# A change to a kernel

A Trainium2 kernel in raw Bass. Each change is traced through the code before it is run; then its result is given, and at the end why.

## The inputs

From the reference program:

~~~python
kernel_name = 'mk_sandwich_d1_jaxref_r4_d1c13b'
_drawn_inputs = setup_inputs
def setup_inputs(seed: int=0):
    np.random.seed(seed)
    _w = jnp.asarray
    def _L0_attn_setup():
        import jax, jax.numpy as jnp
        import numpy as np
        EMBED_DIM = 512
        NUM_HEADS = 16
        HEAD_DIM = EMBED_DIM // NUM_HEADS
        WINDOW = 128
        THETA = 10000.0
        def _rope_cos_sin(seq_len, dim, dtype):
            inv_freq = 1.0 / THETA ** (jnp.arange(0, dim, 2, dtype=jnp.float32) / dim)
            t = jnp.arange(seq_len, dtype=jnp.float32)
            angles = t[:, None] * inv_freq[None, :]
            angles = jnp.repeat(angles, 2, axis=-1)
            return (jnp.cos(angles).astype(dtype), jnp.sin(angles).astype(dtype))
        def _rotate_half(x):
            x2 = x.reshape(*x.shape[:-1], x.shape[-1] // 2, 2)
            rot = jnp.stack([-x2[..., 1], x2[..., 0]], axis=-1)
            return rot.reshape(x.shape)
        key = jax.random.key(seed)
        k1, k2, k3, k4 = jax.random.split(key, 4)
        x = jax.random.normal(k1, (2, 512, EMBED_DIM), dtype=jnp.float32)
        scale = 1.0 / np.sqrt(EMBED_DIM)
        W_qkv = jax.random.normal(k2, (EMBED_DIM, 3 * EMBED_DIM), dtype=jnp.float32) * scale
        W_out = jax.random.normal(k3, (EMBED_DIM, EMBED_DIM), dtype=jnp.float32) * scale
        b_out = jax.random.normal(k4, (EMBED_DIM,), dtype=jnp.float32) * 0.01
        return {'x': x, 'W_qkv': W_qkv, 'W_out': W_out, 'b_out': b_out}
    _L0_attn_in = _L0_attn_setup()
    def _L0_ffn_setup():
        import jax, jax.numpy as jnp
        import numpy as np
        D_MODEL = 512
        D_EXPERT = 2048
        EPS = 1e-08
        def ternary_quant(w):
            scale = jnp.mean(jnp.abs(w)) + EPS
            q = jnp.clip(jnp.round(w / scale), -1.0, 1.0) * scale
            return w + jax.lax.stop_gradient(q - w)
        key = jax.random.key(seed)
        k_x, k_up, k_gate, k_down = jax.random.split(key, 4)
        std_in = 1.0 / np.sqrt(D_MODEL)
        std_exp = 1.0 / np.sqrt(D_EXPERT)
        return {'x': jax.random.normal(k_x, (4, 512, D_MODEL), dtype=jnp.float32), 'W_up': jax.random.normal(k_up, (D_EXPERT, D_MODEL), dtype=jnp.float32) * std_in, 'W_gate': jax.random.normal(k_gate, (D_EXPERT, D_MODEL), dtype=jnp.float32) * std_in, 'W_down': jax.random.normal(k_down, (D_MODEL, D_EXPERT), dtype=jnp.float32) * std_exp}
    _L0_ffn_in = _L0_ffn_setup()
    _d = {'L0_attn_x': _L0_attn_in['x'], 'L0_attn_W_qkv': _L0_attn_in['W_qkv'], 'L0_attn_W_out': _L0_attn_in['W_out'], 'L0_attn_b_out': _L0_attn_in['b_out'], 'L0_ffn_W_up': _L0_ffn_in['W_up'], 'L0_ffn_W_gate': _L0_ffn_in['W_gate'], 'L0_ffn_W_down': _L0_ffn_in['W_down']}
    _x0 = _d['L0_attn_x']
    _d['L0_attn_x'] = jax.random.normal(jax.random.fold_in(jax.random.key(seed), 1), (2, 2048, 512), dtype=_x0.dtype)
    del _x0
    return _d
def setup_inputs(seed=0):
    import zlib
    import numpy as np
    out = dict(_drawn_inputs(seed))
    spreads = {}
    factors = {}
    for name, (base, spread) in spreads.items():
        noise = np.random.default_rng([zlib.crc32(name.encode()), seed]).standard_normal(out[name].shape)
        drawn = base * np.exp(spread * noise) if base else spread * noise
        out[name] = jnp.asarray(drawn.astype(out[name].dtype))
    for name, factor in factors.items():
        out[name] = (out[name] * factor).astype(out[name].dtype)
    return out
~~~

## The kernel

This version passes the check below. Parts that the changes do not touch are left out, as marked.

~~~python
from contextlib import ExitStack
import numpy as np
import concourse.bass as bass
from concourse import mybir
P = 128
F32 = mybir.dt.float32
F16 = mybir.dt.float16
I32 = mybir.dt.int32
ALU = mybir.AluOpType
ACT = mybir.ActivationFunctionType
AX = mybir.AxisListType
D = 512
H = 16
HD = D // H
WINDOW = P
F = 2048
BATCH, SEQ = 2, 2048
TOK = BATCH * SEQ
MT = 512
NM = TOK // MT
TT = MT // P
# ... lines 22 to 27 stand in the diff
QKV_SCALE = 32.0
P_SCALE = 2.0 ** 14
XN_SCALE = 2.0 ** 10
H_SCALE = 2.0 ** -3
# ... lines 32 to 45 stand in the diff
    [("Y", 1, (1, 2))],
    [("Y", 1, (3,)), ("Q", 3, (0,))],
    [("Q", 3, (1, 2, 3))],
    [("K", 3, (0, 1))],
    [("K", 3, (2, 3))],
    [("V", 3, (0, 1, 2))],
    [("V", 3, (3,)), ("Y", 2, (0, 1))],
# ... lines 53 to 67 left out
BEFORE = ([("T", k) for k in range(DC)]
          + [("Q", 0), ("K", 0), ("V", 0), ("Q", 1), ("K", 1)])
AFTER = [("OT", 3)] + [("Y", t) for t in range(TT)]
# ... lines 71 to 75 left out
class Plan:
    def __init__(self, of_previous, of_next):
# ... lines 78 to 82 left out
        self.jobs = []
        self.ends = [[] for _ in self.steps]
        for step in self.steps:
            for kind, idx, _ in step:
                if (kind, idx) not in self.jobs:
                    self.jobs.append((kind, idx))
        for job in self.jobs:
# ... lines 90 to 102 stand in the diff
    if isinstance(value, int) and value <= 0:
        return
    engine.wait_ge(semaphore, value)
def worked_out(engine, *values):
    return [v if isinstance(v, int) else engine.snap(engine.to_reg(v)) for v in values]
def settled(engine, semaphore):
    engine.wait_ge(semaphore, 1)
def layer(nc, x, w_qkv, w_out, b_out, w_up, w_gate, w_down, cos_t, sin_t, bands, ident_in, out):
    with ExitStack() as whole:
        X = whole.enter_context(nc.sbuf_tensor("X", [P, NM * TT, D], F32))
        ident = whole.enter_context(nc.sbuf_tensor("ident", [P, P], F32))
        minus_half = whole.enter_context(nc.sbuf_tensor("minus_half", [P, TT], F32))
        weights = whole.enter_context(nc.sbuf_tensor("weights", [P, D * F // P], F32))
        w_up_in = whole.enter_context(nc.semaphore("w_up_in"))
        partial = whole.enter_context(nc.sbuf_tensor("partial", [P, 3, PARTS], F32))
# ... lines 118 to 120 left out
def attention(nc, X, ident, minus_half, weights, w_up_in, w_up, partial,
              x, w_qkv, w_out, b_out, cos_t, sin_t, bands, ident_in):
    with ExitStack() as ctx:
        def sb(name, shape, dt=F32):
            return ctx.enter_context(nc.sbuf_tensor(name, shape, dt))
        def ps(name):
            return ctx.enter_context(nc.psum_tensor(name, [P, 512], F32))
        def sem(name):
            return ctx.enter_context(nc.semaphore(name))
# ... lines 130 to 132 left out
        cosT = sb("cosT", [P, MT])
        sinT = sb("sinT", [P, MT])
        band = sb("band", [P, 2 * P])
        band0 = sb("band0", [P, 2 * P])
# ... lines 137 to 148 left out
        split = sb("split", [P, 2, 2, MT], F16)
        Qp = sb("Qp", [P, 2, 4, MT], F16)
        Kp = sb("Kp", [P, 2, 4, MT], F16)
        Kc = sb("Kc", [P, H, P], F16)
        Vp = sb("Vp", [P, 2, TT, 4, 2 * HD], F16)
# ... lines 154 to 164 stand in the diff
        wmax, wmax_all, p2, p2_inv, p2_sq = (sb(n, [P, 1]) for n in ("wmax", "wmax_all", "p2", "p2_inv", "p2_sq"))
        wmax_parts = sb("wmax_parts", [P, 3])
        p2_bits = sb("p2_bits", [P, 1], I32)
# ... lines 168 to 183 stand in the diff
        cos_done, swap_done, v_hi_done, v_lo_done = (
            sem("cos_done"), sem("swap_done"), sem("v_hi_done"), sem("v_lo_done"))
        xnT_done, oT_done, y_copied = sem("xnT_done"), sem("oT_done"), sem("y_copied")
        sin_done, rot_done, r_hi_done, r_lo_done = sem("sin_done"), sem("rot_done"), sem("r_hi_done"), sem("r_lo_done")
        k_carried, v_carried = sem("k_carried"), sem("v_carried")
        x_stats, x_mv, x_var, x_rstd, xn_done = sem("x_stats"), sem("x_mv"), sem("x_var"), sem("x_rstd"), sem("xn_done")
        y_stats, y_mv, y_var, y_rstd = sem("y_stats"), sem("y_mv"), sem("y_var"), sem("y_rstd")
        z_done, x1_done = sem("z_done"), sem("x1_done")
        def emptied(engine, job, i):
            kind, idx = job
            i = tile_of(job, i)
            if kind in ("Q", "K"):
                at_least(engine, swap_done, 2 * (i * NG + idx) + (1 if kind == "Q" else 2))
            elif kind == "V":
                at_least(engine, v_lo_done, i * NG + idx + 1)
            elif kind == "OT":
                at_least(engine, oT_done, i * NG + idx + 1)
            elif kind == "T":
                at_least(engine, xnT_done, i * DC + idx + 1)
            elif kind == "Y":
                at_least(engine, y_copied, i * TT + idx + 1)
        block = ctx.enter_context(nc.Block())
        @block.sync
        def _(sp):
            x_tiles = x.rearrange("b (n p) d -> p (b n) d", p=P)
            sp.dma_start(X[:, 0:TT, :], x_tiles[:, 0:TT, :]).then_inc(x0_in, 16)
            sp.dma_start(ident[:], ident_in).then_inc(const_in, 16)
            for part in range(3):
                sp.dma_start(W[:, part], w_qkv[part].rearrange("(c p) n -> p c n", p=P)).then_inc(w_in[part], 16)
            sp.dma_start(band[:], bands[1]).then_inc(const_in, 16)
            sp.dma_start(cosT[:], cos_t[0]).then_inc(table_in, 16)
            sp.dma_start(sinT[:], sin_t[0]).then_inc(table_in, 16)
            sp.dma_start(band0[:], bands[0]).then_inc(band0_in, 16)
            sp.dma_start(X[:, TT:2 * TT, :], x_tiles[:, TT:2 * TT, :]).then_inc(x1_in, 16)
# ... lines 218 to 265 stand in the diff
            macro_tile(NM - 1, LAST)
        @block.gpsimd
        def _(pool):
            pool.memset(minus_half[:], -0.5).then_inc(set_up, 1)
# ... lines 270 to 272 left out
            def rstd_of_x(i):
                moments = worked_out(pool, TT * (i + 1))[0]
                settled(pool, set_up)
                pool.wait_ge(x_mv, moments)
                pool.tensor_scalar(var_x[:], mv_x[:, :, 1], EPS, None, ALU.add).then_inc(x_var, 1)
                pool.wait_ge(x_var, i + 1)
                pool.tensor_tensor(rstd_x[:], var_x[:], minus_half[:], ALU.pow).then_inc(x_rstd, 1)
            def rstd_of_y(i, t):
                n = i * TT + t + 1
                moments = worked_out(pool, n)[0]
                settled(pool, set_up)
                pool.wait_ge(y_mv, moments)
                pool.tensor_scalar(var_y[:, t:t + 1], mv_y[:, t, 1:2], EPS, None, ALU.add).then_inc(y_var, 1)
                pool.wait_ge(y_var, n)
                pool.tensor_tensor(rstd_y[:, t:t + 1], var_y[:, t:t + 1], minus_half[:, t:t + 1],
                                   ALU.pow).then_inc(y_rstd, 1)
            def rotate(i, g):
                n = 2 * (i * NG + g)
                def times_sin(a):
                    pool.wait_ge(swap_done, n + a + 1)
                    pool.tensor_tensor(swp[:, a, :], swp[:, a, :], sinT[:], ALU.mult).then_inc(sin_done, 1)
                def add(a):
                    pool.wait_ge(cos_done, n + a + 1)
                    pool.wait_ge(sin_done, n + a + 1)
                    pool.tensor_tensor(rot[:, a, :], rot[:, a, :], swp[:, a, :], ALU.add).then_inc(rot_done, 1)
                def low(a):
                    pool.wait_ge(r_hi_done, n + a + 1)
                    pool.tensor_tensor(split[:, a, 1], rot[:, a, :], split[:, a, 0], ALU.subtract).then_inc(r_lo_done, 1)
                times_sin(0)
                add(0)
                times_sin(1)
                low(0)
                add(1)
                low(1)
            def residual(i, t):
                pool.wait_ge(z_done, TT * i + t + 1)
                row = X[:, bass.ds(i * TT + t, 1), :]
                pool.tensor_tensor(row, row, y_sb[:, t:t + 1, :], ALU.add).then_inc(x1_done, 1)
            def macro_tile(i, plan):
                for g in range(NG):
                    if plan is not LAST and g == 1:
                        rstd_of_x(i + 1)
                    if plan is not FIRST:
                        rstd_of_y(i - 1, g)
                    if g < 2:
                        rotate(i, g + 2)
                    elif plan is not LAST:
                        rotate(i + 1, g - 2)
                    if plan is not FIRST:
                        residual(i - 1, g)
            rstd_of_x(0)
            pool.wait_ge(wmax_done, 1)
            pool.partition_all_reduce(wmax_all[:], wmax[:], P, bass.bass_isa.ReduceOp.max).then_inc(wmax_spread, 1)
            rotate(0, 0)
            rotate(0, 1)
            macro_tile(0, FIRST)
            with pool.Fori(1, NM - 1) as i:
                macro_tile(i, MIDDLE)
            macro_tile(NM - 1, LAST)
# ... lines 332 to 336 left out
        def _(act):
            def empty(job, i, number, bank):
                kind, g = job
                n = tile_of(job, i) * NG + g
                if kind == "V":
                    act.wait_ge(job_full, number + 1)
                    at_least(act, av_done, (n - 1) * STEPS)
                    at_least(act, v_carried, n - 1)
                    nc.scalar.activation(Vp[:, g % 2, :, :, 0:HD],
                                         J_ps[bank][:].rearrange("p (t h d) -> p t h d", t=TT, h=4),
                                         ACT.Copy).then_inc(v_hi_done, 1)
                elif kind == "OT":
                    act.wait_ge(job_full, number + 1)
                    nc.scalar.activation(oT[:, g, :], J_ps[bank][:], ACT.Copy).then_inc(oT_done, 1)
                elif kind == "T":
                    act.wait_ge(job_full, number + 1)
                    nc.scalar.activation(xnT[:, g, :], J_ps[bank][:], ACT.Identity,
                                         scale=w_scale[:]).then_inc(xnT_done, 1)
            def rotated_high(job, i):
                kind, g = job
                a = "QK".index(kind)
                n = tile_of(job, i) * NG + g
                act.wait_ge(rot_done, 2 * n + a + 1)
                at_least(act, (q_spilled, k_spilled)[a], 16 * n)
                nc.scalar.activation(split[:, a, 0], rot[:, a, :], ACT.Copy).then_inc(r_hi_done, 1)
# ... lines 362 to 379 stand in the diff
                    if u + 1 < UNITS or plan is not LAST:
                        exp(i, u + 1)
                    for job in plan.ends[u]:
                        n = plan.jobs.index(job)
                        empty(job, i, jobs_before(plan, i) + n, bank_of(plan, n))
                    p_high(i, u)
                    if u >= 2:
                        rotations = [(job, i) for job in plan.ends[u - 2]]
                    else:
                        rotations = [(job, i - 1) for job in MIDDLE.ends[u - 2]] if plan is not FIRST else []
                    for job, of in rotations:
                        if job[0] in ("Q", "K"):
# ... lines 392 to 398 stand in the diff
            rotated_high(("Q", 1), -1)
            rotated_high(("K", 1), -1)
            exp(0, 0)
            macro_tile(0, FIRST)
            with act.Fori(1, NM - 1) as i:
# ... lines 404 to 411 stand in the diff
                at = k // 2 * part
                nc.scalar.activation(unused[k % 2][:, at:at + part], weights[:, k * part:(k + 1) * part], ACT.Abs,
                                     accum_out=partial[:, 0, k:k + 1])
        @block.vector
        def _(dve):
            def layer_norm_stats(i, t):
                x_row = X[:, bass.ds(i * TT + t, 1), :]
# ... lines 419 to 425 left out
            def layer_norm(i, t):
                dve.wait_ge(x_rstd, i + 1)
                x_row = X[:, bass.ds(i * TT + t, 1), :]
                nc.vector.tensor_scalar(xn[:, t:t + 1, :], x_row, mv_x[:, t, 0:1], rstd_x[:, t:t + 1],
                                        ALU.subtract, ALU.mult).then_inc(xn_done, 1)
            def empty(job, i, number, bank):
                kind, g = job
                tile = tile_of(job, i)
                n = tile * NG + g
                if kind in ("Q", "K"):
                    a = 0 if kind == "Q" else 1
                    dve.wait_ge(job_full, number + 1)
                    dve.wait_ge(table_in, 32 * (tile + 1))
                    at_least(dve, r_lo_done, 2 * n + a - 1)
                    nc.vector.tensor_tensor(rot[:, a, :], J_ps[bank][:], cosT[:], ALU.mult).then_inc(cos_done, 1)
                    nc.vector.stream_shuffle(swp[:, a, :], J_ps[bank][:],
                                             [d ^ 1 for d in range(HD)]).then_inc(swap_done, 1)
                elif kind == "V":
                    dve.wait_ge(v_hi_done, n + 1)
                    nc.vector.tensor_tensor(Vp[:, g % 2, :, :, HD:2 * HD],
                                            J_ps[bank][:].rearrange("p (t h d) -> p t h d", t=TT, h=4),
                                            Vp[:, g % 2, :, :, 0:HD], ALU.subtract).then_inc(v_lo_done, 1)
                elif kind == "Y":
                    dve.wait_ge(job_full, number + 1)
# ... lines 450 to 460 stand in the diff
                    e = nc.vector.tensor_tensor_reduce(
                        out=prob[:, u % 4, h, :], in0=S_ps[u % 2][:, h * 2 * P:(h + 1) * 2 * P],
                        in1=(band0 if first_tile else band)[:], scale=neg_score_scale[:], scalar=3.0e38,
                        op0=ALU.add, op1=ALU.min, accum_out=peak[:, u % 4, h:h + 1])
# ... lines 465 to 490 stand in the diff
                nc.vector.tensor_copy(Kc[:, 4 * g:4 * g + 4, :], Kp[:, g % 2, :, MT - P:MT]).then_inc(k_carried, 1)
            def carry_v(i, g):
                dve.wait_ge(av_done, (i * NG + g) * STEPS + 2)
                nc.vector.tensor_copy(Vc[:, 4 * g:4 * g + 4, :], Vp[:, g % 2, TT - 1, :, :]).then_inc(v_carried, 1)
# ... lines 495 to 502 left out
            def y_normalise(i, t):
                dve.wait_ge(y_rstd, i * TT + t + 1)
                nc.vector.tensor_scalar(y_sb[:, t, :], y_sb[:, t, :], mv_y[:, t, 0:1], rstd_y[:, t:t + 1],
                                        ALU.subtract, ALU.mult).then_inc(z_done, 1)
            def macro_tile(i, plan):
                for u in range(UNITS):
                    g, s = u // STEPS, u % STEPS
                    if u + 2 < UNITS or plan is not LAST:
                        logits(i, u + 2)
                    for job in plan.ends[u]:
# ... lines 513 to 522 stand in the diff
                        carry_v(i, g)
                    if plan is not LAST:
                        if 4 <= u < 4 + TT:
                            if u == 4:
                                dve.wait_ge(x1_in if plan is FIRST else x_rest_in, 16)
# ... lines 528 to 546 left out
            for part in range(3):
                dve.wait_ge(w_in[part], 16)
# ... lines 549 to 551 left out
            nc.vector.tensor_reduce(wmax[:], wmax_parts[:], AX.X, ALU.max).then_inc(wmax_done, 1)
# ... lines 553 to 558 left out
            nc.vector.reciprocal(p2_inv[:], p2[:]).then_inc(scales, 1)
            nc.vector.tensor_tensor(p2_sq[:], p2[:], p2[:], ALU.mult).then_inc(scales, 1)
            nc.vector.tensor_scalar(o_scale[:], p2[:], 1.0 / (QKV_SCALE * P_SCALE), None, ALU.mult).then_inc(scales, 1)
            dve.wait_ge(scales, 4)
            nc.vector.tensor_scalar(w_scale[:], p2_inv[:], QKV_SCALE, None, ALU.mult).then_inc(scales, 1)
            nc.vector.tensor_scalar(neg_score_scale[:], p2_sq[:], -float(np.float32(HD ** -0.5)) / QKV_SCALE ** 2,
                                    None, ALU.mult).then_inc(scales, 1)
            dve.wait_ge(scales, 7)
            dve.wait_ge(const_in, 32)
# ... lines 568 to 574 stand in the diff
            with dve.Fori(1, NM - 1) as i:
# ... lines 576 to 586 stand in the diff
            for t in range(TT):
                y_normalise(i, t)
        @block.tensor
        def _(pe):
            def score(i, u):
                g, t, pair = u // STEPS % NG, u // 2 % TT, u % 2
# ... lines 593 to 597 left out
                for h in range(2):
# ... lines 599 to 603 left out
                        e = pe.matmul(S_ps[u % 2][:, at + P:at + 2 * P], q, Kp[:, g % 2, head, 0:P],
                                      start=True, stop=True)
                    else:
# ... lines 607 to 636 stand in the diff
                i = tile_of((kind, g), i)
                dst = J_ps[bank]
                e = None
                if kind == "V":
                    if 0 in chunks:
                        pe.wait_ge(xnT_done, DC * (i + 1))
# ... lines 643 to 647 left out
                if kind in ("Q", "K"):
                    s = "QK".index(kind)
                    if 0 in chunks:
                        pe.wait_ge(xnT_done, DC * (i + 1))
# ... lines 652 to 655 left out
                if kind == "Y":
                    if 0 in chunks:
                        pe.wait_ge(oT_done, NG * (i + 1))
# ... lines 659 to 662 left out
                if kind == "OT":
                    pe.wait_ge(o_norm, (i * NG + g + 1) * TT)
# ... lines 665 to 668 left out
                for t in range(TT):
                    e = pe.transpose(dst[:, t * P:(t + 1) * P], src[t], ident[:])
                return e
# ... lines 672 to 683 stand in the diff
            def macro_tile(i, plan):
                for u in range(UNITS):
                    if u + 2 < UNITS or plan is not LAST:
# ... lines 687 to 697 stand in the diff
            pe.wait_ge(set_up, 3)
# ... lines 699 to 719 stand in the diff
        def sb(name, shape, dt=F32):
            return ctx.enter_context(nc.sbuf_tensor(name, shape, dt))
        ternary = [sb("up_q", [P, DC, F], F16), sb("gate_q", [P, DC, F], F16), sb("down_q", [P, FC, D], F16)]
# ... lines 723 to 743 left out
        def ps(name):
            return ctx.enter_context(nc.psum_tensor(name, [P, 512], F32))
        def sem(name):
            return ctx.enter_context(nc.semaphore(name))
        U_ps, G_ps = [ps("U0"), ps("U1")], [ps("G0"), ps("G1")]
        Y_ps = [ps(f"Y{t}") for t in range(TT)]
        up_done, gate_done, sig_done, su_done, hid_done = (
            sem("up_done"), sem("gate_done"), sem("sig_done"), sem("su_done"), sem("hid_done"))
# ... lines 752 to 773 left out
        def _(pool):
            def rstd_of_x(m):
                moments = worked_out(pool, TT * (m + 1))[0]
                settled(pool, x_mv)
                pool.wait_ge(x_mv, moments)
                pool.tensor_scalar(var_x[:], mv_x[:, :, 1], EPS, None, ALU.add).then_inc(x_var, 1)
                pool.wait_ge(x_var, m + 1)
                pool.tensor_tensor(rstd_x[:], var_x[:], minus_half[:], ALU.pow).then_inc(x_rstd, 1)
# ... lines 782 to 967 left out
def quantise(nc, ternary, w_mean, sig_scale, y_scale, y_scale_sq, weights_up, partial, weights):
    COUNT = D * F
    WIDTH = COUNT // P
    with ExitStack() as ctx:
        def sb(name, shape, dt=F32):
            return ctx.enter_context(nc.sbuf_tensor(name, shape, dt))
# ... lines 974 to 982 left out
        (w_gate_in, w_gate_rest_in, w_down_in, w_down_rest_in, ones_set, partial_done, summed,
         total_done, mean_done, thresholds, below_done, ternary_done, prod_done) = (
            ctx.enter_context(nc.semaphore(n)) for n in names)
# ... lines 986 to 1005 left out
        def _(act):
            part = WIDTH // PARTS
# ... lines 1008 to 1070 left out
def kernel(L0_attn_x, L0_attn_W_qkv, L0_attn_W_out, L0_attn_b_out, L0_ffn_W_up, L0_ffn_W_gate, L0_ffn_W_down):
    import concourse.bacc as bacc
    from concourse.bass_utils import run_bass_kernel_spmd
    cos_t, sin_t = rope_tables()
# ... lines 1075 to 1094 left out
~~~

## The check

Each version is built for the chip and then run in the instruction-level simulator with its race detector on. The run must end, and the outputs must be finite and agree with the reference within bounds. A version can fail by a data race, a semaphore race, a deadlock, NaN or inf, wrong values, a read of memory that it has not written, or a refusal by the build. The simulator fills memory that was never written with NaN and refuses most reads of bytes that still belong to an earlier tile. The race detector takes semaphore waits and drains, with what follows from them, as order. Queue order serves between TensorE's matmuls and transposes, except in the row-tile case below; on another engine it does not order a compute instruction's write after an earlier compute instruction's read, whatever the distance. It also counts as data races, when nothing orders them, two engines on one PSUM bank and 32-partition quadrant, reads included; two matmuls from different row tiles of one tiling mode into one bank and quadrant; and two Pool instructions in which different Q7 cores both read or both write the same 16 partitions, the cores being counted from each operand's start partition. A wait on an engine's compute instruction covers its earlier compute instructions. Most reads of SBUF or PSUM bytes last written under another tensor's name are refused, padding included.

## Change 1, to the kernel above

~~~diff
--- before.py
+++ after.py
@@ -22,6 +22,9 @@
 DC = D // P
 NG = H // 4
 STEPS = TT * 2
+LAG = 3
+TURNED = 4
+BANKS = 4
 UNITS = NG * STEPS
 PER_BATCH = SEQ // MT
 EPS = 1e-5
@@ -32,14 +35,14 @@
 PARTS = 16
 NEG = -1.0e38
 FILLER = [
+    [("Q", 2, (0,))],
+    [("Q", 2, (1, 2, 3))],
+    [("K", 2, (0, 1))],
+    [("K", 2, (2, 3)), ("OT", 3, ())],
     [("V", 1, (0, 1))],
     [("V", 1, (2, 3))],
-    [("OT", 3, ())],
     [("Y", 0, (0, 1))],
-    [("Y", 0, (2, 3)), ("Q", 2, (0,))],
-    [("Q", 2, (1, 2, 3))],
-    [("K", 2, (0, 1))],
-    [("K", 2, (2, 3))],
+    [("Y", 0, (2, 3))],
     [("V", 2, (0, 1))],
     [("V", 2, (2, 3))],
     [("Y", 1, (0,))],
@@ -90,13 +93,13 @@
             self.ends[max(s for s, step in enumerate(self.steps) for p in step if p[:2] == job)].append(job)
         assert self.jobs == [job for jobs in self.ends for job in jobs]
 FIRST, MIDDLE, LAST = Plan(False, True), Plan(True, True), Plan(True, False)
-assert len(MIDDLE.jobs) % 2 == 0 and FIRST.jobs[-2:] == MIDDLE.jobs[-2:]
+assert len(MIDDLE.jobs) % BANKS == 0 and FIRST.jobs[-BANKS:] == MIDDLE.jobs[-BANKS:]
 def jobs_before(plan, i):
     if plan is FIRST:
         return len(BEFORE)
     return len(BEFORE) + len(FIRST.jobs) - len(MIDDLE.jobs) + i * len(MIDDLE.jobs)
 def bank_of(plan, n):
-    return (len(BEFORE) + (0 if plan is FIRST else len(FIRST.jobs)) + n) % 2
+    return (len(BEFORE) + (0 if plan is FIRST else len(FIRST.jobs)) + n) % BANKS
 def tile_of(job, i):
     return i - 1 if is_behind(job) else i + 1 if is_ahead(job) else i
 def at_least(engine, semaphore, value):
@@ -154,11 +157,10 @@
         Vc = sb("Vc", [P, H, 2 * HD], F16)
         prob = sb("prob", [P, 4, 2, 2 * P])
         peak = sb("peak", [P, 4, 2])
-        rsum = sb("rsum", [P, 2, 4])
+        rsum = sb("rsum", [P, 4, 4])
         rinv = sb("rinv", [P, 2, 4])
-        p_hi = sb("p_hi", [P, 2, 4, P], F16)
-        p_lo = sb("p_lo", [P, 2, 4, P], F16)
-        o_raw = sb("o_raw", [P, 2, 4, HD])
+        parts = sb("parts", [P, TURNED, 2, 4 * P], F16)
+        turned = weights[:, 3 * DC * D:].bitcast(F16).rearrange("p (u c q) -> p u c q", u=TURNED, c=8)
         o_n = sb("o_n", [P, NG, TT, 4, HD])
         oT = sb("oT", [P, NG, MT])
         y_sb = sb("y_sb", [P, TT, D])
@@ -168,16 +170,16 @@
         w_scale, neg_score_scale, o_scale = (sb(n, [P, 1]) for n in ("w_scale", "neg_score_scale", "o_scale"))
         spill = nc.dram_tensor("spill", [2, 2, P, MT], F16).ap()
         S_ps = [ps("S0"), ps("S1")]
-        PT_ps = [ps("PT0"), ps("PT1")]
         O_ps = [ps("O0"), ps("O1")]
-        J_ps = [ps("J0"), ps("J1")]
+        J_ps = [ps(f"J{b}") for b in range(BANKS)]
         x0_in, x1_in, x_rest_in, wo_in = sem("x0_in"), sem("x1_in"), sem("x_rest_in"), sem("wo_in")
         w_in = [sem(f"w_{part}_in") for part in "qkv"]
         const_in, bias_in, table_in, band0_in = sem("const_in"), sem("bias_in"), sem("table_in"), sem("band0_in")
         q_spilled, k_spilled, q_packed, k_packed = sem("q_spilled"), sem("k_spilled"), sem("q_packed"), sem("k_packed")
         set_up, wmax_parts_done, wmax_done, wmax_spread, scales = (
             sem("set_up"), sem("wmax_parts_done"), sem("wmax_done"), sem("wmax_spread"), sem("scales"))
-        score_done, logit_done, exp_done, pt_done = sem("score_done"), sem("logit_done"), sem("exp_done"), sem("pt_done")
+        score_done, logit_done, exp_done = sem("score_done"), sem("logit_done"), sem("exp_done")
+        p_turned = [sem(f"p_turned{k}") for k in range(TURNED)]
         p_hi_done, p_lo_done, av_done = sem("p_hi_done"), sem("p_lo_done"), sem("av_done")
         o_read, o_inv, o_norm = sem("o_read"), sem("o_inv"), sem("o_norm")
         job_full = sem("job_full")
@@ -218,48 +220,75 @@
             sp.dma_start(Wo[:], w_out.rearrange("(c p) n -> p c n", p=P)).then_inc(wo_in, 16)
             sp.dma_start(bias_bc[:], b_out.rearrange("(a n) -> a n", a=1).to_broadcast([P, D])).then_inc(bias_in, 16)
             sp.dma_start(X[:, 2 * TT:, :], x_tiles[:, 2 * TT:, :]).then_inc(x_rest_in, 16)
-            def pack(i, g):
+            def turn(i, u):
+                split_done, unread = worked_out(sp, i * UNITS + u + 1, i * UNITS + u + 1 - TURNED)
+                settled(sp, const_in)
+                at_least(sp, av_done, unread)
+                sp.wait_ge(p_lo_done, split_done)
+                sp.dma_start_transpose(out=turned[:, u % TURNED],
+                                       in_=parts[:, u % TURNED].rearrange("p s k -> p (s k)")).then_inc(p_turned[u % TURNED], 16)
+            def spill_q(i, g):
                 n = i * NG + g
-                q_split, k_split, packed_before, written, scored, carried = worked_out(
-                    sp, 2 * n + 1, 2 * n + 2, 64 * n, 16 * (n + 1), (n - 1) * STEPS, n - 1)
+                q_split, packed_before = worked_out(sp, 2 * n + 1, 64 * n)
                 sp.wait_ge(r_lo_done, q_split)
                 at_least(sp, q_packed, packed_before)
                 sp.dma_start(spill[0].rearrange("s p t -> p s t"), split[:, 0]).then_inc(q_spilled, 16)
+            def pack_q(i, g):
+                n = i * NG + g
+                written, scored = worked_out(sp, 16 * (n + 1), (n - 1) * STEPS)
                 sp.wait_ge(q_spilled, written)
                 at_least(sp, score_done, scored)
                 for row, part in enumerate((0, 0, 1, 1)):
                     sp.dma_start(Qp[row * HD:(row + 1) * HD, g % 2],
                                  spill[0, part].rearrange("(h d) t -> d h t", h=4)).then_inc(q_packed, 16)
+            def spill_k(i, g):
+                n = i * NG + g
+                k_split, packed_before = worked_out(sp, 2 * n + 2, 64 * n)
                 sp.wait_ge(r_lo_done, k_split)
                 at_least(sp, k_packed, packed_before)
                 sp.dma_start(spill[1].rearrange("s p t -> p s t"), split[:, 1]).then_inc(k_spilled, 16)
+            def pack_k(i, g):
+                n = i * NG + g
+                written, scored, carried = worked_out(sp, 16 * (n + 1), (n - 1) * STEPS, n - 1)
                 sp.wait_ge(k_spilled, written)
+                at_least(sp, score_done, scored)
                 at_least(sp, k_carried, carried)
                 for row, part in enumerate((0, 1, 0, 1)):
                     sp.dma_start(Kp[row * HD:(row + 1) * HD, g % 2],
                                  spill[1, part].rearrange("(h d) t -> d h t", h=4)).then_inc(k_packed, 16)
+            moves = {0: (spill_q, 1, 0), 1: (pack_q, 1, 0), 2: (spill_k, 1, 0), 3: (pack_k, 1, 0),
+                     4: (spill_q, 2, 0), 5: (spill_k, 2, 0), 7: (pack_q, 2, 0), 8: (pack_k, 2, 0),
+                     16: (spill_q, 3, 0), 17: (pack_q, 3, 0), 18: (spill_k, 3, 0), 19: (pack_k, 3, 0),
+                     24: (spill_q, 0, 1), 25: (pack_q, 0, 1), 26: (spill_k, 0, 1), 27: (pack_k, 0, 1)}
             def macro_tile(i, plan):
-                pack(i, 2)
-                pack(i, 3)
-                if plan is LAST:
-                    sp.wait_ge(job_full, jobs_before(plan, i) + plan.jobs.index(("V", 3)) + 1)
-                    sp.dma_start(weights[:].rearrange("p (c n) -> p c n", n=F),
-                                 w_up.rearrange("(c p) n -> p c n", p=P)).then_inc(w_up_in, 16)
-                    return
-                rotations, next_tile = worked_out(sp, 2 * NG * (i + 1), i + 1)
-                used = worked_out(sp, i * UNITS + (NG - 1) * STEPS + 2)[0]
-                sp.wait_ge(cos_done, rotations)
-                sp.wait_ge(sin_done, rotations)
-                sp.dma_start(cosT[:], row(cos_t, next_tile)).then_inc(table_in, 16)
-                sp.dma_start(sinT[:], row(sin_t, next_tile)).then_inc(table_in, 16)
-                pack(i + 1, 0)
-                sp.wait_ge(logit_done, used)
-                sp.dma_start(band0[:], row(bands, next_tile)).then_inc(band0_in, 16)
-                pack(i + 1, 1)
+                for u in range(UNITS):
+                    turn(i, u)
+                    if u in moves:
+                        move, g, ahead = moves[u]
+                        if not (ahead and plan is LAST):
+                            move(i + ahead, g)
+                    if plan is not LAST and u == 19:
+                        rotations, next_tile = worked_out(sp, 2 * NG * (i + 1), i + 1)
+                        sp.wait_ge(cos_done, rotations)
+                        sp.wait_ge(sin_done, rotations)
+                        sp.dma_start(cosT[:], row(cos_t, next_tile)).then_inc(table_in, 16)
+                        sp.dma_start(sinT[:], row(sin_t, next_tile)).then_inc(table_in, 16)
+                    if plan is not LAST and u == 28:
+                        used, next_tile = worked_out(sp, i * UNITS + (NG - 1) * STEPS + 2, i + 1)
+                        sp.wait_ge(logit_done, used)
+                        sp.dma_start(band0[:], row(bands, next_tile)).then_inc(band0_in, 16)
+                    if plan is LAST and u == UNITS - 1:
+                        sp.wait_ge(job_full, jobs_before(plan, i) + plan.jobs.index(("V", 3)) + 1)
+                        sp.dma_start(weights[:, 0:3 * DC * D].rearrange("p (c n) -> p c n", n=F),
+                                     w_up[0:3 * P].rearrange("(c p) n -> p c n", p=P)).then_inc(w_up_in, 16)
+                        sp.wait_ge(av_done, NM * UNITS)
+                        sp.dma_start(weights[:, 3 * DC * D:], w_up[3 * P:]).then_inc(w_up_in, 16)
             def row(t, n):
                 return t[bass.ds(n, 1)].rearrange("a p k -> (a p) k")
-            pack(0, 0)
-            pack(0, 1)
+            spill_q(0, 0)
+            pack_q(0, 0)
+            spill_k(0, 0)
+            pack_k(0, 0)
             macro_tile(0, FIRST)
             with sp.Fori(1, NM - 1) as i:
                 macro_tile(i, MIDDLE)
@@ -362,18 +391,17 @@
             def exp(i, u):
                 act.wait_ge(logit_done, i * UNITS + u + 1)
                 if u % 2 == 0:
-                    at_least(act, o_inv, i * (UNITS // 2) + u // 2 - 1)
+                    at_least(act, o_inv, i * (UNITS // 2) + u // 2 - 3)
                 for h in range(2):
                     col = 2 * (u % 2) + h
                     e = nc.scalar.activation(prob[:, u % 4, h, :], prob[:, u % 4, h, :], ACT.Exp,
                                              bias=peak[:, u % 4, h:h + 1], scale=-1.0,
-                                             accum_out=rsum[:, u // 2 % 2, col:col + 1])
+                                             accum_out=rsum[:, u // 2 % 4, col:col + 1])
                 e.then_inc(exp_done, 1)
             def p_high(i, u):
-                act.wait_ge(pt_done, i * UNITS + u + 1)
-                at_least(act, av_done, i * UNITS + u - 1)
-                nc.scalar.activation(p_hi[:, u % 2, :, :],
-                                     PT_ps[u % 2][:].rearrange("p (a k) -> p a k", a=4),
+                act.wait_ge(exp_done, i * UNITS + u + 1)
+                at_least(act, p_turned[u % TURNED], 16 * (i * (UNITS // TURNED) + u // TURNED))
+                nc.scalar.activation(parts[:, u % TURNED, 0, :], prob[:, u % 4].rearrange("p h k -> p (h k)"),
                                      ACT.Copy, scale=P_SCALE).then_inc(p_hi_done, 1)
             def macro_tile(i, plan):
                 for u in range(UNITS):
@@ -392,7 +420,7 @@
                             rotated_high(job, of)
             act.wait_ge(scales, 7)
             for n, job in enumerate(BEFORE):
-                empty(job, -1, n, n % 2)
+                empty(job, -1, n, n % BANKS)
                 if job == ("V", 0):
                     rotated_high(("Q", 0), -1)
                     rotated_high(("K", 0), -1)
@@ -404,8 +432,8 @@
                 macro_tile(i, MIDDLE)
             macro_tile(NM - 1, LAST)
             done = jobs_before(LAST, NM - 1) + len(LAST.jobs)
-            empty(AFTER[0], NM, done, done % 2)
-            act.wait_ge(w_up_in, 16)
+            empty(AFTER[0], NM, done, done % BANKS)
+            act.wait_ge(w_up_in, 32)
             part = D * F // P // PARTS
             unused = [t[:].rearrange("p c n -> p (c n)").bitcast(F16) for t in (xn, xnT)]
             for k in range(PARTS):
@@ -450,11 +478,11 @@
                     nc.vector.tensor_tensor(y_sb[:, g, :], J_ps[bank][:], bias_bc[:], ALU.add).then_inc(y_copied, 1)
             def logits(i, u):
                 first_tile = u // 2 % TT == 0
-                scored, transposed, bands_in = worked_out(
+                scored, halved, bands_in = worked_out(
                     dve, i * UNITS + u + 1, i * UNITS + u - 3, 16 * (i + 1 + u // UNITS))
                 settled(dve, x0_in)
                 dve.wait_ge(score_done, scored)
-                at_least(dve, pt_done, transposed)
+                at_least(dve, p_lo_done, halved)
                 if first_tile and u % 2 == 0:
                     dve.wait_ge(band0_in, bands_in)
                 for h in range(2):
@@ -465,26 +493,25 @@
                 e.then_inc(logit_done, 1)
             def p_low(i, u):
                 dve.wait_ge(p_hi_done, i * UNITS + u + 1)
-                at_least(dve, av_done, i * UNITS + u - 1)
-                nc.vector.scalar_tensor_tensor(p_lo[:, u % 2, :, :],
-                                               PT_ps[u % 2][:].rearrange("p (a k) -> p a k", a=4), P_SCALE,
-                                               p_hi[:, u % 2, :, :], ALU.mult, ALU.subtract).then_inc(p_lo_done, 1)
+                nc.vector.scalar_tensor_tensor(parts[:, u % TURNED, 1, :], prob[:, u % 4].rearrange("p h k -> p (h k)"),
+                                               P_SCALE, parts[:, u % TURNED, 0, :],
+                                               ALU.mult, ALU.subtract).then_inc(p_lo_done, 1)
             def normalise(i, k, plan=None):
                 tile = i * (UNITS // 2) + k
                 g, t = k // TT, k % TT
-                dve.wait_ge(av_done, 2 * tile + 2)
-                nc.vector.tensor_reduce(
-                    o_raw[:, k % 2, :, :],
-                    O_ps[k % 2][:, 0:4 * 2 * HD].rearrange("p (h s d) -> p h d s", h=4, s=2),
-                    AX.X, ALU.add).then_inc(o_read, 1)
-                nc.vector.reciprocal(rinv[:, k % 2, :], rsum[:, k % 2, :]).then_inc(o_inv, 1)
-                dve.wait_ge(o_read, tile + 1)
-                dve.wait_ge(o_inv, tile + 1)
                 if t == 0 and plan is not FIRST:
                     before = jobs_before(plan, i)
                     dve.wait_ge(job_full, before + plan.jobs.index(("OT", 3)) + 1 if g == NG - 1 else before)
+                dve.wait_ge(av_done, 2 * tile + 2)
+                nc.vector.tensor_reduce(
+                    o_n[:, g, t, :, :],
+                    O_ps[k % 2][:, 0:4 * 2 * HD].rearrange("p (h s d) -> p h d s", h=4, s=2),
+                    AX.X, ALU.add).then_inc(o_read, 1)
+                nc.vector.reciprocal(rinv[:, k % 2, :], rsum[:, k % 4, :]).then_inc(o_inv, 1)
+                dve.wait_ge(o_read, tile + 1)
+                dve.wait_ge(o_inv, tile + 1)
                 nc.vector.scalar_tensor_tensor(
-                    o_n[:, g, t, :, :], o_raw[:, k % 2, :, :], o_scale[:],
+                    o_n[:, g, t, :, :], o_n[:, g, t, :, :], o_scale[:],
                     rinv[:, k % 2, :].unsqueeze(2).to_broadcast([P, 4, HD]), ALU.mult, ALU.mult).then_inc(o_norm, 1)
             def carry_k(i, g):
                 dve.wait_ge(score_done, (i * NG + g) * STEPS + 2)
@@ -513,10 +540,10 @@
                         n = plan.jobs.index(job)
                         empty(job, i, jobs_before(plan, i) + n, bank_of(plan, n))
                     p_low(i, u)
-                    if u % 2 == 0 and u > 0:
-                        normalise(i, u // 2 - 1, plan)
-                    if u == 0 and plan is not FIRST:
-                        normalise(i - 1, UNITS // 2 - 1)
+                    if u % 2 == 0 and u >= LAG + 1:
+                        normalise(i, (u - LAG - 1) // 2, plan)
+                    if u % 2 == 0 and u < LAG + 1 and plan is not FIRST:
+                        normalise(i - 1, UNITS // 2 + (u - LAG - 1) // 2)
                     if s == 3:
                         carry_k(i, g)
                     if s == 5:
@@ -568,7 +595,7 @@
             dve.wait_ge(bias_in, 16)
             dve.wait_ge(set_up, 3)
             for n, job in enumerate(BEFORE):
-                empty(job, -1, n, n % 2)
+                empty(job, -1, n, n % BANKS)
             logits(0, 0)
             logits(0, 1)
             macro_tile(0, FIRST)
@@ -576,11 +603,12 @@
                 macro_tile(i, MIDDLE)
             macro_tile(NM - 1, LAST)
             i = NM - 1
+            normalise(i, UNITS // 2 - 2)
             normalise(i, UNITS // 2 - 1)
             done = jobs_before(LAST, i) + len(LAST.jobs)
             dve.wait_ge(x1_done, TT * (NM - 1))
             for n, job in enumerate(AFTER):
-                empty(job, NM, done + n, (done + n) % 2)
+                empty(job, NM, done + n, (done + n) % BANKS)
                 if job[0] == "Y":
                     y_statistics(i, job[1])
                     y_moments(i, job[1])
@@ -607,30 +635,23 @@
                         e = pe.matmul(S_ps[u % 2][:, at:at + 2 * P], q, Kp[:, g % 2, head, (t - 1) * P:(t + 1) * P],
                                       start=True, stop=True)
                 e.then_inc(score_done, 1)
-            def transpose_probs(i, u):
-                pe.wait_ge(exp_done, i * UNITS + u + 1)
-                at_least(pe, p_lo_done, i * UNITS + u - 1)
-                for a in range(4):
-                    e = pe.transpose(PT_ps[u % 2][:, a * P:(a + 1) * P],
-                                     prob[:, u % 4, a // 2, (a % 2) * P:(a % 2 + 1) * P], ident[:])
-                e.then_inc(pt_done, 1)
             def weighted_values(i, u):
                 g, t, pair = u // STEPS, u // 2 % TT, u % 2
                 tile = i * (UNITS // 2) + u // 2
                 if u % STEPS == 0:
                     pe.wait_ge(v_lo_done, i * NG + g + 1)
-                pe.wait_ge(p_lo_done, i * UNITS + u + 1)
+                pe.wait_ge(p_turned[u % TURNED], 16 * (i * (UNITS // TURNED) + u // TURNED + 1))
                 if pair == 0:
                     at_least(pe, o_read, tile - 1)
                 for h in range(2):
                     head = 2 * pair + h
                     dst = O_ps[u // 2 % 2][:, head * 2 * HD:(head + 1) * 2 * HD]
-                    for n, (key_tile, part) in enumerate(((0, p_hi), (1, p_hi), (0, p_lo), (1, p_lo))):
+                    for n, (key_tile, part) in enumerate(((0, 0), (1, 0), (0, 1), (1, 1))):
                         if t == 0 and key_tile == 0:
                             v = Vc[:, 4 * g + head, :]
                         else:
                             v = Vp[:, g % 2, t - 1 + key_tile, head, :]
-                        e = pe.matmul(dst, part[:, u % 2, 2 * h + key_tile, :], v, start=(n == 0), stop=(n == 3))
+                        e = pe.matmul(dst, turned[:, u % TURNED, 4 * part + 2 * h + key_tile, :], v, start=(n == 0), stop=(n == 3))
                 e.then_inc(av_done, 1)
             def work(piece, i, bank):
                 kind, g, chunks = piece
@@ -672,12 +693,12 @@
             def fill(piece, i, plan):
                 n = plan.jobs.index(piece[:2])
                 if 0 in piece[2] or not piece[2]:
-                    if n >= 2:
-                        emptied(pe, plan.jobs[n - 2], i)
+                    if n >= BANKS:
+                        emptied(pe, plan.jobs[n - BANKS], i)
                     elif plan is FIRST:
-                        emptied(pe, BEFORE[n - 2], -1)
+                        emptied(pe, BEFORE[n - BANKS], -1)
                     else:
-                        emptied(pe, MIDDLE.jobs[n - 2], i - 1)
+                        emptied(pe, MIDDLE.jobs[n - BANKS], i - 1)
                 e = work(piece, i, bank_of(plan, n))
                 if e is not None:
                     e.then_inc(job_full, 1)
@@ -687,11 +708,10 @@
                         score(i, u + 2)
                     for piece in plan.steps[u]:
                         fill(piece, i, plan)
-                    transpose_probs(i, u)
-                    if u > 0:
-                        weighted_values(i, u - 1)
+                    if u >= LAG:
+                        weighted_values(i, u - LAG)
                     elif plan is not FIRST:
-                        weighted_values(i - 1, UNITS - 1)
+                        weighted_values(i - 1, UNITS + u - LAG)
             pe.wait_ge(const_in, 32)
             for part in range(3):
                 pe.wait_ge(w_in[part], 16)
@@ -699,21 +719,22 @@
             pe.wait_ge(wo_in, 16)
             whole_jobs = {"Q": (0, 1, 2, 3), "K": (0, 1, 2, 3), "V": (0, 1, 2, 3), "Y": (0, 1, 2, 3)}
             for n, job in enumerate(BEFORE):
-                if n >= 2:
-                    emptied(pe, BEFORE[n - 2], -1)
-                work((*job, whole_jobs.get(job[0], ())), -1, n % 2).then_inc(job_full, 1)
+                if n >= BANKS:
+                    emptied(pe, BEFORE[n - BANKS], -1)
+                work((*job, whole_jobs.get(job[0], ())), -1, n % BANKS).then_inc(job_full, 1)
             score(0, 0)
             score(0, 1)
             macro_tile(0, FIRST)
             with pe.Fori(1, NM - 1) as i:
                 macro_tile(i, MIDDLE)
             macro_tile(NM - 1, LAST)
-            weighted_values(NM - 1, UNITS - 1)
+            for u in range(UNITS - LAG, UNITS):
+                weighted_values(NM - 1, u)
             done = jobs_before(LAST, NM - 1) + len(LAST.jobs)
             for n, job in enumerate(AFTER):
-                before = (LAST.jobs + AFTER)[len(LAST.jobs) + n - 2]
-                emptied(pe, before, NM if before in AFTER and n >= 2 else NM - 1)
-                work((*job, whole_jobs.get(job[0], ())), NM, (done + n) % 2).then_inc(job_full, 1)
+                before = (LAST.jobs + AFTER)[len(LAST.jobs) + n - BANKS]
+                emptied(pe, before, NM if before in AFTER and n >= BANKS else NM - 1)
+                work((*job, whole_jobs.get(job[0], ())), NM, (done + n) % BANKS).then_inc(job_full, 1)
 def ffn(nc, X, ident, minus_half, weights, partial, w_gate, w_down, out):
     FC = F // P
     with ExitStack() as ctx:
~~~

### Trace

1. Hunks in diff order.
- Constants: LAG=3, TURNED=4, BANKS=4. FILLER: first eight steps become Q2 (0,1), K2 (2,3, with OT3 at 3), V1 (4,5), Y0 (6,7).
- Plan assert, `bank_of`: modulo 4.
- Buffers: `rsum` 4 slots; `parts` replaces `p_hi`/`p_lo`; `turned` views `weights[:, 3*DC*D:]`; `o_raw` gone.
- PSUM: PT0/PT1 removed, J has four banks. Semaphores `p_turned[4]` replace `pt_done`.
- SP: `turn`, split spill/pack, `moves`, two w_up loads.
- ACT: `exp`, `p_high`, `w_up_in` 32. DVE: `logits`, `p_low`, `normalise`. PE: `transpose_probs` removed, `weighted_values` lags by 3, bank distance 4.

2. Space and shapes. PSUM: S 2 + O 2 + J 4 = 8 banks, each 512 fp32 = 2 KiB. `weights` has 8192 fp32 columns; `turned` takes 6144..8191, which is 2048 fp32 = 4096 fp16 = 4·8·128. The view is exact. `parts` is 8 KiB against 4 KiB plus 1 KiB removed, so growth is small. W's placement is left out; the attention weights hold 3·DC·D = 6144 columns, the boundary used.

3. Does the transpose obey its rules? `sp.dma_start_transpose(out=turned[:, u % TURNED], in_=parts[...])` is fp16, 128 partitions, SBUF destination, issued from SP. The Trainium skill's DMA page requires 2-byte dtype, a partition count that is a multiple of 16, and HWDGE. All are met, and only SP transposes, so the page's warning about two streams does not arise. Block c of `turned` is the transpose of columns c·128: part s, head h, key tile k gives 4s+2h+k, matching `4 * part + 2 * h + key_tile`.

4. Slots of `parts` and `turned`. For u=4, i=0: `p_high` waits `p_turned[0]` ≥ 16·1, i.e. turn(0) landed. `p_low` waits `p_hi_done` 5, which carries that. turn(4) waits `av_done` ≥ 1 and `p_lo_done` ≥ 5. PE waits `p_turned[0]` ≥ 32. At i=3, u=6: ACT 16·(24+1)=400, PE 416. Can two increments of one `p_turned` be in flight together? turn(u+4) needs av(u), which needed turn(u) full; they cannot. First trips have unread ≤ 0 and return as ints.

5. `settled(sp, const_in)` waits for 1 on a semaphore with two DMAs. Can either increment meet it? The first turn follows `spill_q(0,0)`, whose `r_lo_done` descends from DVE and PE waits of 32 on `const_in`. Both increments are already ordered before it.

6. `prob`, `rsum`, `o_n`. `logits(u)` waits `p_lo_done` u−3, i.e. p_low(u−4), itself after p_high(u−4) and exp(u−4). `exp` waits `o_inv` tile−3, the reciprocal of tile−4: right for four slots. `normalise` now reduces directly into `o_n`, and the OT wait was moved ahead of it, so PE's earlier read is ordered. `rinv` reuse at k is covered by the previous `o_inv` wait, which follows the multiply of k−2.

7. `normalise` indices. u=4 → 0; u=30 → 13; next tile u=0 → 16+(−4)//2 = 14, u=2 → 15; the tail does 14 and 15. PE step 2 does unit 31 of the previous tile, so OT3 at step 3 has its o_norm 16·i after DVE step 2. No cycle.

8. Banks. BEFORE is 9 jobs; MIDDLE has T, Q, K, V, OT and Y four times each, 24; FIRST 19. Number 9+19=28 gives bank 0 for MIDDLE n=0, matching `jobs_before` 4+24i mod 4. FIRST n=0 is bank 1 and empties BEFORE[5], bank 1. AFTER n=4 reuses OT3's bank with NM; consistent.

9. V buffers under the longer lag. V2 ends at step 9; ACT waits `av_done` 32i+8, i.e. unit 7, issued at PE step 10. PE step 10 needs score(12), covered by DVE step 8, and Y1's bank, held by job 6−4=2, OT3. PE is not behind V2, so this resolves. V1 at step 5 needs 32i, done at PE step 2.

10. SP is in order and now carries every transpose, so each blocking move matters. At u=4, `spill_q(i,2)` waits `r_lo_done` of Q2. In Pool, `rstd_of_y(i - 1, g)` precedes `rotate(i, g + 2)`, so Q2's low part also waits for Y0's moments, and Y0 now ends at step 7. While SP blocks after turn(4), PE passes step 7 (Y0's last chunk, then unit 4) and stops at step 8 on unit 5. DVE passes step 7, since `normalise` at step 6 needs unit 3, and stops at step 8, whose `normalise` (k=2) needs unit 5. So Y0's moments must be issued on DVE by the end of step 7.

11. Does DVE issue them there? The calls to `y_statistics` and `y_moments` inside `macro_tile` lie in the omitted lines. The Y copy is at step 7 before `p_low`, but the printed lines do not show whether the statistics follow in that same step. Printed lines give neither a cycle nor a guarantee. FIRST has no such Pool wait.

12. Other moves. Q1/K1 spills at u=0,2 need ACT steps up to 1. Group 3's at 16..19 leave DVE until step 19 against Q3/K3 ends 13 and 15. Score(8) at PE step 6 needs packs at u=1,3; score(16) at 14 needs 7,8; score(24) at 22 needs 17,19; score(32) at 30 needs 25,27. All precede. band0 at u=28 needs logits(25), DVE step 23.

13. w_up: 3·P rows fill columns 0..6143 after V3's job; the last P rows fill the `turned` area after `av_done` = NM·UNITS. ACT waits for 32, the sum. Bytes are covered under the same tensor name.

14. Weighing. The riskiest new access is the transpose into `turned`, closed by `at_least(sp, av_done, unread)` and the `p_turned` waits. The remaining danger is the hang of step 10 if the omitted Y0 statistics fall outside step 7. No printed line produces a failure; a pass is the likelier forecast, with deadlock as the runner-up.

Verdict before the run: it passes the check (chance of passing: 66 in 100).

### Result

The version deadlocked.

~~~text
DeadlockException: Deadlock detected!
simulate(): machine quiescent with 24 timeline(s) still parked — deadlock:
  Core 0: DVE waits for ACT, ACT waits for PL, PL waits for DVE.
  The program has branches, so an instruction said to be still to come may never run.
  Core 0: DVE is stuck at I-3066 (TensorScalarPtr, kernel.py:496): p_hi_d
~~~

## Trying a fix

The message has DVE parked in `p_low` on `p_hi_done`, ACT waiting for Pool and Pool for DVE; its tail is cut. Step 10 followed Pool's order only through SP. With the new `FILLER`, Q2 ends at step 1, so ACT runs `rotated_high(("Q", 2), i)` at step 3, before `p_high(i, 4)`, and waits on `rot_done`. Pool reaches `rotate(i, 2)` only after `rstd_of_y(i - 1, 0)`, whose moments cannot precede Y0's copy at DVE step 7. DVE cannot pass `p_low(i, 4)`. Formerly Y0 ended at step 4 and Q2 at 5. Pool must rotate group 2 before Y0's variance. Only `g == 0` is inverted: Y1 still ends before Q3. Y0's delay also holds `residual(i - 1, 0)` ahead of `rstd_of_x(i + 1)`, likely risky against left-out layer-norm lines, so that goes first too.

~~~diff
--- before.py
+++ after.py
@@ -340,7 +340,5 @@
             def macro_tile(i, plan):
                 for g in range(NG):
-                    if plan is not LAST and g == 1:
-                        rstd_of_x(i + 1)
-                    if plan is not FIRST:
+                    if plan is not FIRST and g > 0:
                         rstd_of_y(i - 1, g)
                     if g < 2:
@@ -348,4 +346,8 @@
                     elif plan is not LAST:
                         rotate(i + 1, g - 2)
+                    if plan is not FIRST and g == 0:
+                        rstd_of_y(i - 1, g)
+                    if plan is not LAST and g == 0:
+                        rstd_of_x(i + 1)
                     if plan is not FIRST:
                         residual(i - 1, g)
~~~

Pool now finishes Q2 and K2 from DVE steps 1 and 3 and ACT steps 3 and 5, so ACT reaches `p_high(i, 4)` and DVE reaches Y0. Y0's reciprocal root then waits for nothing later than its own moments. The sequence in FIRST is unchanged, and every count stays. The remaining risks are left-out steps that place normalisation and the next tile's Q0 and K0 against SP's blocking moves, and races that the deadlock hid. A pass is more likely than not. Chance of passing: 70 in 100.

The patched version passed the check.

The run confirms that the patch, with both of its moves, ends the deadlock; it was not run on a chip. By the printed lines, rotating group 2 ahead of Y0's variance is the move that breaks the reported cycle. This cures the fault and keeps every part of the change. It gives up starting Y0's variance before that rotation ends. "Only `g == 0` is inverted" is shown by printed lines just against `g == 1`; the rest of the schedule is left out. Moving `rstd_of_x(i + 1)` rests on a guess at left-out lines, and no run tested it alone.

## Why change 1 failed

The rule comes from the code: each engine issues its own stream in order, so a wait delays everything behind it, needed or not. In the kernel before the change, ACT wanted Q2's rotation only at step 7, after DVE's Y0 copy at step 4, so the same Pool order did no harm. A chip should hang too (not run): the Trainium skill's page on hangs names unsatisfiable semaphore waits as a cause.

The trace in hindsight. Step 10 went wrong. It saw that `rstd_of_y` stands before Pool's rotation, but followed the delay only into SP's `spill_q`, and wrote "DVE passes step 7". It never asked what else waits for that rotation, though `act.wait_ge(rot_done, 2 * n + a + 1)` and `plan.ends[u - 2]` are printed. PE does not get through step 7 either, because unit 4 is never turned: at i=1, SP waits inside `turn(i, 4)` for `p_lo_done` 37, not after it as step 10 has it.

Step 11's "neither a cycle nor a guarantee" is therefore false: the cycle closes before step 7, wherever after the Y0 copy the moments stand. Step 14 repeats the error: its "No printed line produces a failure" is false, and the hang does not depend on the omitted Y0 statistics falling outside step 7.

The SP danger named in step 10 has the same root, and the patched version no longer has `rstd_of_y(i - 1, 0)` before `rotate(i, 2)`.

To carry over. When a schedule table moves jobs, compare the new order with the fixed order of every engine that serves them, and list every waiter on a delayed result, here ACT's `rotated_high` as well as SP's spill.
